# A change to a kernel

A Trainium2 kernel in Tile for eight cores. Each change is traced through the code before it is run; then its result is given, and at the end why.

## The inputs

From the reference program:

~~~python
kernel_name = 'mk_cond_resid_d1_seqx_r2_f8b336'
_drawn_inputs = setup_float32
def setup_float32(seed: int=0):
    np.random.seed(seed)
    _w = jnp.asarray
    def _rec_inputs():
        import jax
        import jax.numpy as jnp
        _rk = jax.random.key(0)
        x = -0.000125 + 0.9999 * jax.random.normal(jax.random.fold_in(_rk, 1), (4, 1024, 1024), jnp.float32)
        _lenS = 1024 - jax.random.randint(jax.random.fold_in(_rk, 7), (4,), 0, max(1, 1024 // 4) + 1, jnp.int32)
        _lenS2 = 1024 - jax.random.randint(jax.random.fold_in(_rk, 8), (4,), 0, max(1, 1024 // 4) + 1, jnp.int32)
        cond_2048 = 7.82532e-05 + 0.0100527 * jax.random.normal(jax.random.fold_in(_rk, 11), (4, 1024), jnp.float32)
        return (x, cond_2048)
    x, cond_2048 = _rec_inputs()
    def _L0_cond_setup():
        import jax, jax.numpy as jnp
        import numpy as np
        NUM_BLOCKS = 8
        NUM_LAYERS = 4
        EPS = 1e-06
        key = jax.random.key(0)
        ks = jax.random.split(key, 6)
        B, S, H = (4, 2048, 1024)
        inputs = jax.random.normal(ks[0], (B, S, H), dtype=jnp.float32)
        query_vectors = jax.random.normal(ks[1], (NUM_LAYERS, H), dtype=jnp.float32) * 0.01
        lim = float(np.sqrt(6.0 / (H + H)))
        Wk = jax.random.uniform(ks[2], (H, H), minval=-lim, maxval=lim, dtype=jnp.float32)
        Wo = jax.random.uniform(ks[3], (H, H), minval=-lim, maxval=lim, dtype=jnp.float32)
        rms_weight = jnp.ones((H,), dtype=jnp.float32)
        ln_gamma = jnp.ones((H,), dtype=jnp.float32)
        ln_beta = jnp.zeros((H,), dtype=jnp.float32)
        return {'inputs': inputs, 'layer_idx': 1, 'rms_weight': rms_weight, 'query_vectors': query_vectors, 'Wk': Wk, 'Wo': Wo, 'ln_gamma': ln_gamma, 'ln_beta': ln_beta}
    _L0_cond_all = _L0_cond_setup()
    _L0_cond_in = {k: v for k, v in _L0_cond_all.items() if k in ('rms_weight', 'Wk', 'Wo', 'ln_gamma', 'ln_beta')}
    del _L0_cond_all
    return {'x': x, 'cond_2048': cond_2048, 'L0_cond_rms_weight': _L0_cond_in['rms_weight'], 'L0_cond_Wk': _L0_cond_in['Wk'], 'L0_cond_Wo': _L0_cond_in['Wo'], 'L0_cond_ln_gamma': _L0_cond_in['ln_gamma'], 'L0_cond_ln_beta': _L0_cond_in['ln_beta']}
def setup_float32(seed=0):
    import zlib
    import numpy as np
    out = dict(_drawn_inputs(seed))
    spreads = {'L0_cond_rms_weight': (1.0, 0.6),
     'L0_cond_ln_gamma': (1.0, 0.2),
     'L0_cond_ln_beta': (0.0, 0.1)}
    factors = {}
    for name, (base, spread) in spreads.items():
        noise = np.random.default_rng([zlib.crc32(name.encode()), seed]).standard_normal(out[name].shape)
        drawn = base * np.exp(spread * noise) if base else spread * noise
        out[name] = jnp.asarray(drawn.astype(out[name].dtype))
    for name, factor in factors.items():
        out[name] = (out[name] * factor).astype(out[name].dtype)
    return out
def setup_inputs():
    return {k: jnp.asarray(v).astype(jnp.bfloat16) for k, v in setup_float32(0).items()}
~~~

## The kernel

This version passes the check below.

~~~python
from concourse import mybir, bass
from concourse.libnrt import ArmIdentity
from concourse.masks import make_identity
from concourse.kernels.custom_comms.operand import get_peer_info
AX8 = ("core_a", "core_b", "hbm")
BF = mybir.dt.bfloat16
F32 = mybir.dt.float32
ACT = mybir.ActivationFunctionType
ALU = mybir.AluOpType
AXL = mybir.AxisListType
POOL = mybir.EngineType.Pool
SP = mybir.EngineType.SP
H = 1024
R8 = 8
CH = 8
def input_shard_spec():
    return {
        "x": (None, AX8, None),
        "L0_cond_Wk": (AX8, None),
        "L0_cond_Wo": (AX8, None),
    }
def kernel(tc, ins, outs):
    nc = tc.nc
    x, out = ins["x"], outs[0]
    phys = {ArmIdentity(k, n=128).logical: ArmIdentity(k, n=128).pa for k in range(128)}
    groups = [[0], [1], [2, 3]]
    HALF = [slice(0, 512), slice(512, 1024)]
    def send_mask(info):
        mask = info.peer_dma_mask
        return mask
    def after(inst, dep):
        tc.add_manual_dep(
            inst.ins, dep.ins.name,
            mybir.DependencyInfo(mybir.DependencyClass.Sync, mybir.DependencyReason.DATA),
            reason="keep the DMA engines free for the exchange",
        )
    with (
        tc.sbuf_pool(name="sb", bufs=1) as sb,
        tc.tile_pool(name="ps", bufs=1, space=bass.MemoryType.PSUM) as ps,
        tc.tile_pool(name="ps_s", bufs=2, space=bass.MemoryType.PSUM) as ps_s,
        tc.manual_schedule(),
    ):
        xs = [sb.tile([128, H], BF, name=f"x{b}") for b in range(4)]
        wk = [sb.tile([128, 512], BF, name=f"wk{h}") for h in range(2)]
        wo = [sb.tile([128, 512], BF, name=f"wo{h}") for h in range(2)]
        rq = sb.tile([8, 2, 128], BF, name="rq")
        gam = sb.tile([128, H], BF, name="gam")
        bet = sb.tile([128, H], BF, name="bet")
        nc.sync.dma_start(out=xs[0][:], in_=x[0])
        for h in range(2):
            nc.sync.dma_start(out=wk[h][:], in_=ins["L0_cond_Wk"][:, HALF[h]])
        nc.sync.dma_start(out=rq[:, 0], in_=ins["L0_cond_rms_weight"][:].rearrange("(r p) -> r p", p=128))
        nc.sync.dma_start(out=rq[:, 1], in_=ins["cond_2048"][1].rearrange("(r p) -> r p", p=128))
        for h in range(2):
            nc.sync.dma_start(out=wo[h][:], in_=ins["L0_cond_Wo"][:, HALF[h]])
        nc.scalar.preload_act_table_set("natural_log_exp_and_others")
        zero = sb.tile([128, 512], BF, name="zero")
        nc.vector.memset(zero[:], 0.0)
        ones_c = sb.tile([128, 1], BF, name="ones_c")
        nc.vector.memset(ones_c[:], 1.0)
        inv_h = sb.tile([128, 128], BF, name="inv_h")
        nc.vector.memset(inv_h[:], 1.0 / H)
        ones_r = sb.tile([32, 128], BF, name="ones_r")
        nc.vector.memset(ones_r[:], 1.0)
        eps = sb.tile([128, 1], F32, name="eps")
        nc.vector.memset(eps[:], 1e-6)
        ident = sb.tile([128, 128], BF, name="ident")
        make_identity(nc, ident[:])
        ident32 = sb.tile([32, 32], F32, name="ident32")
        make_identity(nc, ident32[:])
        def per_group(name, shape, dt):
            return [sb.tile(shape(len(g)), dt, name=f"{name}{i}") for i, g in enumerate(groups)]
        bl = per_group("bl", lambda nb: [128, nb * CH], BF)
        ball = per_group("ball", lambda nb: [128, R8, nb * CH], BF)
        stl = per_group("stl", lambda nb: [128, 16 * nb], BF)
        stall = per_group("stall", lambda nb: [128, R8, 16 * nb], BF)
        pwl = per_group("pwl", lambda nb: [8 * nb, 128], BF)
        pwall = per_group("pwall", lambda nb: [8 * nb, R8, 128], BF)
        res0 = [sb.tile([128, 512], BF, name=f"res0_{h}") for h in range(2)]
        res = [None] + [sb.tile([128, H], BF, name=f"res{b}") for b in range(1, 4)]
        early = tuple(range(1, 8))
        pairs = {(5, 0): 6, (3, 0): 7, (1, 1): 2, (5, 1): 6, (3, 1): 7}
        rcv = [[]] + [[None] + [sb.tile([128, H], BF, name=f"rcv{b}_{r}") for r in range(1, 8)] for b in range(1, 4)]
        rch = {}
        for h in range(2):
            for r in early:
                if (r, h) in pairs:
                    rcp = sb.tile([128, 2, 512], BF, name=f"rcp{r}_{h}")
                    rch[r, h], rch[pairs[r, h], h] = rcp[:, 0], rcp[:, 1]
                    rch[r, h, "pair"] = rcp[:]
                elif (r, h) not in rch:
                    rch[r, h] = sb.tile([128, 512], BF, name=f"rch{r}_{h}")[:]
        xb = [sb.tile([128, H], BF, name=f"xb{b}") for b in range(4)]
        wkT = [sb.tile([128, 4, 128], BF, name=f"wkT{h}") for h in range(2)]
        woT = [sb.tile([128, 4, 128], BF, name=f"woT{h}") for h in range(2)]
        rwq = sb.tile([8, 128], BF, name="rwq")
        rwqT = sb.tile([128, 8], BF, name="rwqT")
        pwTl = sb.tile([128, 10], BF, name="pwTl")
        nc.vector.memset(pwTl[:, 0:1], 0.5)
        nc.vector.memset(pwTl[:, 9:10], 1.0)
        pwTall = sb.tile([128, R8, 10], BF, name="pwTall")
        x0T = [sb.tile([128, 4, 128], BF, name=f"x0T{h}") for h in range(2)]
        gram = [sb.tile([8, 9], BF, name=f"gram{k}") for k in range(2)]
        xsq = sb.tile([128, H], BF, name="xsq")
        qx = sb.tile([128, 1], F32, name="qx")
        warm = ps.tile([128, 512], F32, name="warm", tag="A0")
        for _ in range(5):
            nc.tensor.matmul(warm[:], zero[:, 0:128], zero[:], start=True, stop=True)
        nc.tensor.matmul(warm[:, 0:128], zero[:, 0:128], zero[:, 0:128], start=True, stop=True)
        shared = [t[:] for t in ball + stall + pwall + [pwTall]]
        seconds = {(s, h) for (_, h), s in pairs.items()}
        shared += [t[:] for bb in rcv for t in bb[1:]]
        shared += [t for k, t in rch.items() if len(k) == 3 or (k not in pairs and k not in seconds)]
        with tc.collective(replica_groups=[list(range(8))], shared_outs=shared, sems=10 + 1 + 2 + 7 * 4 + 7) as cc:
            sem_b, sem_s, sem_p = cc.sems[0:3], cc.sems[3:6], cc.sems[6:9]
            sem_pT, told = cc.sems[9:11]
            sent = {8: cc.sems[11], 16: cc.sems[12]}
            it = iter(cc.sems[13:])
            sem_t = [[None] + [next(it) for _ in range(7)] for b in range(4)]
            sem_h = {r: next(it) for r in early}
            def bcast(dst, src, sem):
                cc.remote_dma_broadcast_einops(
                    dst[:], src[:], remote_sem=sem, local_sem=told, repeat="R p f -> S p R f")
                if src is not pwl[-1]:
                    told_inc(src)
                cc.wait_inc(sem, 16, acquire=[dst[:]])
            def told_inc(src, block=False):
                cc.wait_inc(
                    told, nc.gpsimd.remote_dma_broadcast_local_sem_inc, acquire_for_writing=[src[:]],
                    block_collective=block)
            def sums_mm(i, pb, which):
                for k in which:
                    for c in range(CH):
                        nc.tensor.matmul(
                            pb[:, k * CH + c: k * CH + c + 1],
                            xs[groups[i][k]][:, c * 128:(c + 1) * 128], ones_c[:], start=True, stop=True)
            def busy(into, count, width):
                for _ in range(count):
                    nc.tensor.matmul(into[:, 512 - width:512], zero[:, 0:128], zero[:, 0:width], start=True, stop=True)
            def transpose(w, h):
                pt = ps.tile([128, 4, 128], BF, name="pt", tag=f"C{h}")
                for c in range(4):
                    nc.tensor.transpose(pt[:, c, :], w[h][:, c * 128:(c + 1) * 128], ident[:])
                return pt
            def bview(i):
                return ball[i][:].rearrange("p r (b c) -> p c (r b)", c=CH)
            def keys_mm(i):
                pk = ps_s.tile([128, 8 * len(groups[i])], F32, name="pk", tag="sm")
                for c in range(CH):
                    nc.tensor.matmul(pk[:], wkT[c // 4][:, c % 4, :], bview(i)[:, c], start=(c == 0), stop=(c == CH - 1))
                return pk
            def key_stats(i, pk):
                n = 8 * len(groups[i])
                if i == 0:
                    op = nc.vector.tensor_copy(out=stl[i][:, n:2 * n], in_=pk[:])
                    nc.scalar.activation(out=stl[i][:, 0:n], in_=pk[:], func=ACT.Square)
                else:
                    nc.scalar.activation(out=stl[i][:, 0:n], in_=pk[:], func=ACT.Square)
                    op = nc.scalar.copy(out=stl[i][:, n:2 * n], in_=pk[:])
                bcast(stall[i], stl[i], sem_s[i])
                return op
            def stats_mm(i):
                n = 8 * len(groups[i])
                m = 128 if i == 0 else n
                psq = ps_s.tile([128, 512], F32, name="psq", tag="sm")
                pdot = ps.tile([128, 512], F32, name="pdot", tag="B0")
                for r in range(R8):
                    nc.tensor.matmul(psq[0:m, 0:n], inv_h[:, 0:m], stall[i][:, r, 0:n], start=(r == 0), stop=(r == R8 - 1))
                for r in range(R8):
                    nc.tensor.matmul(
                        pdot[0:m, 0:n], rwqT[:, r:r + 1].to_broadcast([128, m]), stall[i][:, r, n:2 * n],
                        start=(r == 0), stop=(r == R8 - 1))
                return psq[0:m, 0:n], pdot[0:m, 0:n]
            def pw_mm(i):
                pool, tag = (ps, "C0") if i == 0 else (ps_s, "sm")
                pp = pool.tile([8 * len(groups[i]), 128], F32, name="pp", tag=tag)
                for c in range(CH):
                    nc.tensor.matmul(pp[:], bview(i)[:, c], woT[c // 4][:, c % 4, :], start=(c == 0), stop=(c == CH - 1))
                return pp
            def pw_copy(i, pp):
                if i < 2:
                    return nc.vector.tensor_copy(out=pwl[i][:], in_=pp[:])
                return nc.scalar.copy(out=pwl[i][:], in_=pp[:])
            def pw_bcast(i):
                bcast(pwall[i], pwl[i], sem_p[i])
            class Softmax:
                def __init__(self, i):
                    self.i, self.nb = i, len(groups[i])
                    self.n = n = 8 * self.nb
                    nb = self.nb
                    m = self.m = 128 if i == 0 else n
                    self.lnv = sb.tile([m, n], F32, name=f"lnv{i}")
                    self.rst = sb.tile([m, n], F32, name=f"rst{i}")
                    self.s = sb.tile([m, 8, nb], F32, name=f"s{i}")
                    self.nm = sb.tile([m, nb], F32, name=f"nm{i}")
                    self.e = sb.tile([m, 8, nb], F32, name=f"e{i}")
                    self.es = sb.tile([m, nb], F32, name=f"es{i}")
                    self.ej = sb.tile([n, 8, nb], F32, name=f"ej{i}")
                    self.w = sb.tile([n, nb], BF, name=f"w{i}")
                def rstd(self, pst):
                    self.pst = pst
                    nc.scalar.activation(out=self.lnv[:], in_=pst[0], func=ACT.Ln, bias=eps[0:self.m, 0:1])
                    nc.scalar.activation(out=self.rst[:], in_=self.lnv[:], func=ACT.Exp, scale=-0.5)
                def score(self):
                    nc.vector.tensor_tensor(
                        out=self.s[:].rearrange("n j b -> n (j b)"), in0=self.pst[1], in1=self.rst[:],
                        op=ALU.mult)
                def top(self):
                    nc.vector.tensor_reduce(
                        out=self.nm[:], in_=self.s[:].rearrange("n j b -> n b j"), axis=AXL.X, op=ALU.max, negate=True)
                def exp(self, k=0):
                    nc.scalar.activation(
                        out=self.e[:, :, k], in_=self.s[:, :, k], func=ACT.Exp, bias=self.nm[:, k:k + 1],
                        accum_out=self.es[:, k:k + 1])
                def own(self, k=0):
                    idv = ident32[0:self.n, 0:self.n].rearrange("n (j b) -> n j b", b=self.nb)
                    nc.vector.scalar_tensor_tensor(
                        out=self.ej[:, :, k], in0=self.e[0:self.n, :, k], scalar=self.es[0:self.n, k:k + 1],
                        in1=idv[:, :, k], op0=ALU.mult, op1=ALU.mult, accum_out=self.w[:, k:k + 1])
                    return self.w[:, k:k + 1].to_broadcast([self.n, 128])
                def total(self, k=0):
                    nc.vector.reciprocal(self.es[:, k:k + 1], self.es[:, k:k + 1])
                def row(self):
                    wb = sb.tile([self.m, 8], BF, name=f"wb{self.i}")
                    nc.vector.tensor_scalar(
                        out=wb[:], in0=self.e[:, :, 0], scalar1=self.es[:, 0:1], scalar2=None, op0=ALU.mult)
                    wr = sb.tile([self.m, 9], F32, name=f"wr{self.i}")
                    nc.vector.tensor_copy(out=wr[:, 1:9], in_=wb[:])
                    return wr
            def y_tiles(b):
                return [ps.tile([128, 512], F32, name=f"y{h}", tag=f"{'AC'[b % 2]}{h}") for h in range(2)]
            def y_half(b, y, h):
                nc.tensor.matmul(y[h][:], ident[:], xs[b][:, HALF[h]], start=True, stop=False)
            def y_x(b):
                y = y_tiles(b)
                for h in range(2):
                    y_half(b, y, h)
                return y
            def affine(dst, row, h, dep):
                after(nc.sync.dma_start(out=dst[:, HALF[h]], in_=ins[row][HALF[h]].partition_broadcast(128)), dep)
            def xb_half(h):
                nc.vector.tensor_tensor(
                    out=xb[0][:, HALF[h]], in0=xs[0][:, HALF[h]], in1=bet[:, HALF[h]], op=ALU.add)
            def xb_add(b, cols=slice(0, H)):
                nc.gpsimd.tensor_tensor(out=xb[b][:, cols], in0=xs[b][:, cols], in1=bet[:, cols], op=ALU.add)
            def p_half(i, y, lh, h):
                pwf = pwall[i][:].rearrange("n r f -> n (r f)")
                nc.tensor.matmul(y[h][:], lh, pwf[:, HALF[h]], start=False, stop=True)
            def p_mm(i, y, lh):
                for h in range(2):
                    p_half(i, y, lh, h)
            class Rows:
                def __init__(self, b, y):
                    self.b, self.y = b, y
                    self.mv = sb.tile([128, 2], F32, name=f"mv{b}")
                    self.rs = sb.tile([128, 1], F32, name=f"rs{b}")
                    self.nmr = sb.tile([128, 1], F32, name=f"nmr{b}")
                    self.negm = None
                    self.z = [sb.tile([128, 512], BF, name=f"z{b}_{h}") for h in range(2)]
                    self.dst = [res0[h][:] if b == 0 else res[b][:, HALF[h]] for h in range(2)]
                def stats(self):
                    bn = sb.tile([128, 2, 6], F32, name=f"bn{self.b}")
                    for h in range(2):
                        nc.vector.bn_stats(out=bn[:, h], in_=self.y[h][:])
                    nc.vector.bn_aggr(out=self.mv[:], in_=bn[:].rearrange("p a b -> p (a b)"))
                def stats_by_products(self, pu, wr):
                    acc = sb.tile([128, 9], F32, name="acc")
                    exx = sb.tile([128, 1], F32, name="exx")
                    self.negm = wr[:, 0:1]
                    nc.vector.tensor_scalar(
                        out=self.negm, in0=pu[:, 0:1], scalar1=-2.0 / H, scalar2=None, op0=ALU.mult)
                    nc.vector.scalar_tensor_tensor(
                        out=acc[:], in0=pu[:, 0:9], scalar=2.0 / H, in1=wr[:], op0=ALU.mult, op1=ALU.mult,
                        accum_out=exx[:])
                    nc.scalar.activation(out=self.mv[:, 1:2], in_=exx[:], func=ACT.Relu, bias=qx[:, 0:1])
                def rstd(self):
                    lv = sb.tile([128, 1], F32, name=f"lv{self.b}")
                    nc.scalar.activation(out=lv[:], in_=self.mv[:, 1:2], func=ACT.Ln, bias=eps[:, 0:1])
                    nc.scalar.activation(out=self.rs[:], in_=lv[:], func=ACT.Exp, scale=-0.5)
                def centre(self):
                    mean, op = (self.mv[:, 0:1], ALU.subtract) if self.negm is None else (self.negm, ALU.add)
                    nc.vector.scalar_tensor_tensor(
                        out=self.z[0][:], in0=self.y[0][:], scalar=mean, in1=gam[:, HALF[0]], op0=op, op1=ALU.mult)
                def shift(self):
                    if self.negm is None:
                        nc.vector.tensor_scalar(
                            out=self.nmr[:], in0=self.mv[:, 0:1], scalar1=self.rs[:, 0:1], scalar2=-1.0,
                            op0=ALU.mult, op1=ALU.mult)
                    else:
                        nc.scalar.activation(out=self.nmr[:], in_=self.negm, func=ACT.Identity, scale=self.rs[:, 0:1])
                def first(self):
                    nc.vector.scalar_tensor_tensor(
                        out=self.dst[0], in0=self.z[0][:], scalar=self.rs[:, 0:1], in1=xb[self.b][:, HALF[0]],
                        op0=ALU.mult, op1=ALU.add)
                def norm(self, h=1):
                    nc.scalar.activation(
                        out=self.z[h][:], in_=self.y[h][:], func=ACT.Identity, scale=self.rs[:, 0:1], bias=self.nmr[:, 0:1])
                def gain(self, h=1):
                    nc.vector.tensor_tensor(out=self.z[h][:], in0=self.z[h][:], in1=gam[:, HALF[h]], op=ALU.mult)
                def second(self, h=1):
                    nc.vector.tensor_tensor(out=self.dst[h], in0=self.z[h][:], in1=xb[self.b][:, HALF[h]], op=ALU.add)
            def send(b, h=0):
                for arm in tc.SwitchCoreId([POOL], n=128):
                    r = arm.logical % 8
                    base = arm.logical - r
                    if r == 0:
                        for s in range(1, 8):
                            inc = send_mask(get_peer_info(phys[base + s], arm.pa)).bit_count()
                            if b == 0:
                                cc.wait_inc(sem_h[s] if h else sem_t[0][s], inc, acquire=[rch[s, h]])
                            else:
                                cc.wait_inc(sem_t[b][s], inc, acquire=[rcv[b][s][:]])
                        continue
                    info = get_peer_info(arm.pa, phys[base])
                    if b == 0:
                        dst, src, sem = rch[r, h], res0[h][:], sem_h[r] if h else sem_t[0][r]
                    else:
                        dst, src, sem = rcv[b][r][:], res[b][:], sem_t[b][r]
                    mask = send_mask(info)
                    cc.remote_dma(
                        dst, src, remote_sem=sem, local_sem=sent[mask.bit_count()], pid=info.peer_pid,
                        routing_id=info.peer_routing_id, dma_engine_mask=mask)
                    cc.wait_inc(
                        sent[mask.bit_count()], mask.bit_count(), acquire_for_writing=[src], block_collective=b == 3)
            pb0 = ps_s.tile([128, CH], F32, name="pb", tag="sm")
            sums_mm(0, pb0, [0])
            busy(warm, 1, 192)
            bl0 = nc.vector.tensor_copy(out=bl[0][:], in_=pb0[:])
            bcast(ball[0], bl[0], sem_b[0])
            after(nc.sync.dma_start(out=xs[1][:], in_=x[1]), bl0)
            affine(bet, "L0_cond_ln_beta", 0, bl0)
            nc.gpsimd.tensor_tensor(out=rwq[:], in0=rq[:, 0], in1=rq[:, 1], op=ALU.mult)
            nc.scalar.activation(out=xsq[:], in_=xs[0][:], func=ACT.Square, scale=1.0 / 32, accum_out=qx[:])
            pt = transpose(wk, 0)
            nc.vector.tensor_copy(out=wkT[0][:], in_=pt[:])
            pt = ps.tile([128, 2, 128], BF, name="pt", tag="C1")
            for c in range(2):
                nc.tensor.transpose(pt[:, c, :], wk[1][:, c * 128:(c + 1) * 128], ident[:])
            nc.scalar.copy(out=wkT[1][:, 0:2], in_=pt[:])
            pt = ps.tile([128, 2, 128], BF, name="pt", tag="B0")
            for c in range(2):
                nc.tensor.transpose(pt[:, c, :], wk[1][:, (c + 2) * 128:(c + 3) * 128], ident[:])
            nc.vector.tensor_copy(out=wkT[1][:, 2:4], in_=pt[:])
            busy(warm, 1, 128)
            prw = ps_s.tile([128, 8], BF, name="prw", tag="sm")
            nc.tensor.transpose(prw[:], rwq[:], ident[0:8, 0:8])
            pk = keys_mm(0)
            pt0 = transpose(wo, 0)
            pt1 = transpose(wo, 1)
            px = [ps.tile([128, 4, 128], BF, name=f"px{h}", tag=f"B{h}") for h in range(2)]
            for c in range(CH):
                nc.tensor.transpose(px[c // 4][:, c % 4], xs[0][:, c * 128:(c + 1) * 128], ident[:])
            y = y_tiles(0)
            y_half(0, y, 0)
            kq = key_stats(0, pk)
            affine(gam, "L0_cond_ln_gamma", 0, kq)
            nc.scalar.copy(out=woT[0][:], in_=pt0[:])
            nc.vector.tensor_copy(out=woT[1][:], in_=pt1[:])
            rw = nc.vector.tensor_copy(out=rwqT[:], in_=prw[:])
            affine(bet, "L0_cond_ln_beta", 1, rw)
            affine(gam, "L0_cond_ln_gamma", 1, rw)
            nc.vector.tensor_copy(out=x0T[0][:], in_=px[0][:])
            nc.scalar.copy(out=x0T[1][:], in_=px[1][:])
            sm = [Softmax(i) for i in range(3)]
            ppT = ps_s.tile([128, 8], F32, name="ppT", tag="sm")
            for c in range(CH):
                nc.tensor.matmul(ppT[:], woT[c // 4][:, c % 4, :], bview(0)[:, c], start=(c == 0), stop=(c == CH - 1))
            nc.vector.tensor_copy(out=pwTl[:, 1:9], in_=ppT[:])
            bcast(pwTall, pwTl, sem_pT)
            pst = stats_mm(0)
            pb = ps_s.tile([128, CH], F32, name="pb", tag="sm")
            sums_mm(1, pb, [0])
            pp = pw_mm(0)
            sm[0].rstd(pst)
            xb_half(0)
            sm[0].score()
            after(nc.sync.dma_start(out=xs[2][:], in_=x[2]), nc.vector.tensor_copy(out=bl[1][:], in_=pb[:]))
            bcast(ball[1], bl[1], sem_b[1])
            sm[0].top()
            pu = ps.tile([128, 16], F32, name="pu", tag="B0")
            pgr = ps.tile([8, 16], F32, name="pgr", tag="B1")
            for r in range(R8):
                nc.tensor.matmul(
                    pgr[:, 0:9], pwTall[:, r, 1:9], pwTall[:, r, 1:10], start=(r == 0), stop=(r == R8 - 1))
            for r in range(R8):
                nc.tensor.matmul(pu[:, 0:9], x0T[r // 4][:, r % 4], pwTall[:, r, 0:9], start=(r == 0), stop=False)
            sm[0].exp()
            pw_copy(0, pp)
            pw_bcast(0)
            nc.vector.tensor_scalar(out=gram[0][:], in0=pgr[:, 0:9], scalar1=0.5, scalar2=None, op0=ALU.mult)
            sm[0].total()
            nc.vector.scalar_tensor_tensor(
                out=gram[1][:], in0=pgr[:, 0:9], scalar=0.5, in1=gram[0][:], op0=ALU.mult, op1=ALU.subtract)
            lh = sm[0].own()
            wr = sm[0].row()
            pk = keys_mm(1)
            kq = key_stats(1, pk)
            after(nc.sync.dma_start(out=xs[3][:], in_=x[3]), kq)
            for k in range(2):
                nc.tensor.matmul(pu[:, 0:1], lh, gram[k][:, 8:9], start=False, stop=False)
                nc.tensor.matmul(pu[:, 1:9], lh, gram[k][:, 0:8], start=False, stop=(k == 1))
            p_half(0, y, lh, 0)
            y_half(0, y, 1)
            p_half(0, y, lh, 1)
            xb_add(1, HALF[0])
            rows = Rows(0, y)
            rows.stats_by_products(pu, wr)
            y = y_tiles(1)
            pst = stats_mm(1)
            pp = pw_mm(1)
            for h in range(2):
                y_half(1, y, h)
            idle = ps.tile([128, 512], F32, name="idle", tag="B1")
            busy(idle, 1, 512)
            pb = ps_s.tile([128, 2 * CH], F32, name="pb", tag="sm")
            sums_mm(2, pb, [0, 1])
            rows.rstd()
            rows.shift()
            sm[1].rstd(pst)
            rows.centre()
            rows.norm()
            rows.first()
            send(0, 0)
            sm[1].score()
            pw_copy(1, pp)
            pw_bcast(1)
            sm[1].top()
            xb_half(1)
            sm[1].exp()
            sm[1].total()
            rows.gain()
            lh = sm[1].own()
            rows.second()
            send(0, 1)
            p_mm(1, y, lh)
            busy(idle, 3, 512)
            nc.scalar.copy(out=bl[2][:], in_=pb[:])
            bcast(ball[2], bl[2], sem_b[2])
            xb_add(1, HALF[1])
            rows = Rows(1, y)
            rows.stats()
            pk = keys_mm(2)
            key_stats(2, pk)
            rows.rstd()
            pp = pw_mm(2)
            pw_copy(2, pp)
            pw_bcast(2)
            y_next = y_x(2)
            pst = stats_mm(2)
            for b in range(1, 4):
                if b > 1:
                    rows = Rows(b, y)
                    rows.stats()
                    rows.rstd()
                rows.centre()
                rows.shift()
                rows.norm()
                rows.first()
                if b == 1:
                    sm[2].rstd(pst)
                    xb_add(2)
                rows.gain()
                if b == 1:
                    sm[2].score()
                rows.second()
                if b == 1:
                    sm[2].top()
                    sm[2].exp(0)
                    sm[2].exp(1)
                if b < 3:
                    y = y_next
                    sm[2].total(b - 1)
                    lh = sm[2].own(b - 1)
                    p_mm(2, y, lh)
                if b == 3:
                    told_inc(pwl[-1], block=True)
                send(b)
                if b == 1:
                    xb_add(3)
                    y_next = y_x(3)
        def store(dst, src):
            nc.sync.dma_start(out=dst, in_=src)
        def rows_of(b, r, cols=slice(0, H), other=None):
            if other is None:
                return out[b, r * 128:(r + 1) * 128, cols]
            return out[b].rearrange("(n p) c -> p n c", p=128)[:, r:other + 1:other - r, cols]
        def pair(r, h):
            return rows_of(0, r, HALF[h], pairs[r, h]), rch[r, h, "pair"]
        order = (1, 2, 4, 5, 3, 6, 7)
        stores = [(rows_of(0, 0, HALF[0]), res0[0][:])]
        stores += [(rows_of(0, r, HALF[0]), rch[r, 0]) for r in (1, 2, 4)]
        stores += [(rows_of(0, 0, HALF[1]), res0[1][:])]
        stores += [pair(5, 0), pair(3, 0), pair(1, 1)]
        stores += [(rows_of(0, 4, HALF[1]), rch[4, 1])]
        stores += [pair(5, 1), pair(3, 1)]
        stores += [(rows_of(b, r), (rcv[b][r] if r else res[b])[:]) for b in range(1, 4) for r in (0,) + order]
        for part in (stores[:-4], stores[-4:]):
            for arm in tc.SwitchCoreId([SP], n=128):
                if arm.logical % 8 == 0:
                    for each in part:
                        store(*each)
            if part[-1] is not stores[-1]:
                nc.sync.keepalive_nop([nc.sync.lower_ap(t) for t in [t[:] for t in ball + stall + pwall + [pwTall]] + [src for _, src in part]])
~~~

## The check

Each version is built for the chip and then run in the instruction-level simulator with its race detector on. The run must end, and the outputs must be finite and agree with the reference within bounds. A version can fail by a data race, a semaphore race, a deadlock, NaN or inf, wrong values, a read of memory that it has not written, or a refusal by the build. The simulator fills memory that was never written with NaN and refuses most reads of bytes that still belong to an earlier tile. Tile gives a tile its slot at its first write; tiles of one tag take their slots in the order in which the code first writes them, while other ready work may be reordered; a deadlock over slots is found when the kernel is built.

## Change 1, to the kernel above

~~~diff
--- before.py
+++ after.py
@@ -94,6 +94,8 @@
         wkT = [sb.tile([128, 4, 128], BF, name=f"wkT{h}") for h in range(2)]
         woT = [sb.tile([128, 4, 128], BF, name=f"woT{h}") for h in range(2)]
         rwq = sb.tile([8, 128], BF, name="rwq")
+        neg_half = sb.tile([128, 1], F32, name="neg_half")
+        nc.gpsimd.memset(neg_half[:], -0.5)
         rwqT = sb.tile([128, 8], BF, name="rwqT")
         pwTl = sb.tile([128, 10], BF, name="pwTl")
         nc.vector.memset(pwTl[:, 0:1], 0.5)
@@ -274,9 +276,8 @@
                         accum_out=exx[:])
                     nc.scalar.activation(out=self.mv[:, 1:2], in_=exx[:], func=ACT.Relu, bias=qx[:, 0:1])
                 def rstd(self):
-                    lv = sb.tile([128, 1], F32, name=f"lv{self.b}")
-                    nc.scalar.activation(out=lv[:], in_=self.mv[:, 1:2], func=ACT.Ln, bias=eps[:, 0:1])
-                    nc.scalar.activation(out=self.rs[:], in_=lv[:], func=ACT.Exp, scale=-0.5)
+                    nc.gpsimd.scalar_tensor_tensor(
+                        out=self.rs[:], in0=self.mv[:, 1:2], scalar=1e-6, in1=neg_half[:], op0=ALU.add, op1=ALU.pow)
                 def centre(self):
                     mean, op = (self.mv[:, 0:1], ALU.subtract) if self.negm is None else (self.negm, ALU.add)
                     nc.vector.scalar_tensor_tensor(
~~~

### Trace

1. The diff, in order.
   - Hunk 1 adds `neg_half`, a `[128, 1]` F32 SBUF tile from `sb`, and a GpSimd `memset` of it to -0.5. It takes no semaphore, PSUM bank or shared tag.
   - Hunk 2 replaces the body of `Rows.rstd`. The tile `lv{b}` and two ScalarE activations (`Ln` with bias `eps`, then `Exp` with scale -0.5) go. One GpSimd `scalar_tensor_tensor` comes: `in0=self.mv[:, 1:2]`, immediate `scalar=1e-6`, `in1=neg_half[:]`, `op0=ALU.add`, `op1=ALU.pow`, output `self.rs[:]`.

2. Arithmetic. With in0 = v, the new form gives (v + 1e-6) ** (-0.5). The old form gave exp(-0.5 · ln(v + 1e-6)), with `eps` memset to 1e-6. The operand order `(in0 op0 scalar) op1 in1` is the one that `centre` uses: `(y - mean) * gam`. The base is therefore the variance and the exponent is -0.5, not the reverse. The values agree up to rounding.

3. Can the base be negative or zero? For b = 0, `self.mv[:, 1:2]` is written by `nc.scalar.activation(... func=ACT.Relu, bias=qx[:, 0:1])`, so it is at least 0, and adding 1e-6 keeps it positive. For b = 1..3 it comes from `bn_aggr`, whose column 1 is a variance of rows with spread near 1. The power is finite in every trip.

4. Who writes each operand first? `neg_half` is written once, in the setup before `sm` or `Rows` exist, under that name in the enclosing scope, so the method sees it as a closure. `mv` is written in `stats_by_products` for b = 0 and in `stats` for b = 1, 2, 3. The calls run `rows.stats_by_products(pu, wr)` then `rows.rstd()`; `rows.stats()` then `rows.rstd()` for b = 1; and inside the loop the same order under `if b > 1`. No read precedes its write.

5. Legality on GpSimd. Shapes are `[128,1]`, F32, all in SBUF: `mv`, `neg_half` and `rs` come from `sb`. The bar on GpSimd touching PSUM is not met, since the PSUM tile `y` is read by `bn_stats` on VectorE, not here. Does GpSimd accept `scalar_tensor_tensor` with `pow`? The Trainium skill does not say; it describes the engine as running software kernels dispatched by opcode. The printed lines show only `tensor_tensor` and `memset`-like work there, so this point stays open.

6. Synchronisation of the new edges. ScalarE or VectorE writes `mv`, GpSimd reads it, and `rs` goes to VectorE (`first`, `shift`) and ScalarE (`norm`, `shift` for b = 0). All are tracked tiles, and Tile draws the semaphores for them, crossing engines as it does for `xb_add`. GpSimd to GpSimd: `neg_half` written by one Pool instruction and read by another uses the same partitions, hence the same Q7 core, so the cross-core staleness hazard does not arise.

7. Could the Pool queue stall in a cycle? It also carries `bcast`, `send`, and `cc.wait_inc`, under `tc.manual_schedule()`. For b = 0, `rows.rstd()` follows `bcast(ball[1]...)`, `bcast(stall[1]...)` and `xb_add(1, HALF[0])`, and precedes `send(0, 0)`, which needs `first` and hence `rs`. The rstd needs `exx`, from `pu`, from `pwTall` and `lh`; these come from exchanges issued earlier.
   - For b = 1, `rstd` comes after `bcast(stall[2])` inside `key_stats(2, pk)` and before `pw_bcast(2)`. Its input needs `p_mm(1, y, lh)`, fed by `pwall[1]`, issued before. `y_next` and `stats_mm(2)` follow and are not among its inputs.
   - For b = 3, `rstd` precedes `told_inc(pwl[-1], block=True)` and `send(3)`. Its `stats` needs `y` from `p_mm(2, y, lh)` in trip b = 2, with `pwall[2]` already under way.
   In each trip the Pool waits on work whose own exchanges stand ahead of it.

8. A blocking wait ahead of rstd? `send(b)` blocks the collective only at `b == 3`, and `told_inc` blocks only for the last. Neither stands ahead of an `rstd`. The `SwitchCoreId([POOL])` arms of `send(0, 0)` are on the same engine; the rstd precedes them in program order, outside any arm.

9. Removed work. `lv` had no other reader, and `eps` still serves `Softmax.rstd`. The table set `natural_log_exp_and_others` still serves `Ln` and `Exp` there. `rs` has one writer per b.

10. Space: one `[128, 1]` F32 tile added, four removed, so SBUF does not grow.

11. Forecast: a pass. The riskiest new access is the Pool instruction reading `mv` and writing `rs` between exchanges; its inputs depend only on earlier-issued broadcasts, and `send` sits after it. The remaining doubt is whether the build takes `pow` in this form on GpSimd.

Verdict before the run: it passes the check (chance of passing: 77 in 100).

### Result

The version was refused by the build.

~~~text
ValueError: I-506: Engine Pool is invalid for TensorScalarPtr instruction. Must be DVE. A scalar_tensor_tensor runs only on the Vector engine (DVE), and the compiler refuses the program. Use nc.vector.scalar_tensor_tensor
~~~

## Trying a fix

Step 5 left open whether GpSimd takes `scalar_tensor_tensor` with `pow`; the message answers the first half. It refuses engine Pool for the `TensorScalarPtr` instruction that a `scalar_tensor_tensor` becomes, before any operator or value matters. Hunk 2 put that call into `Rows.rstd` as `nc.gpsimd.scalar_tensor_tensor`; every other printed `scalar_tensor_tensor` is on `nc.vector`, so no second place needs mending. A repair has to keep (v + 1e-6) ** (-0.5) on GpSimd without the fused form. `xb_add` and `rwq` show `nc.gpsimd.tensor_tensor` accepted, and `eps` already holds 1e-6 per partition. One `tensor_tensor` can add `eps`, and a second can raise the sum to `neg_half`. Moving the call to VectorE would give up the change's choice of engine.

~~~diff
--- before.py
+++ after.py
@@ -277,6 +277,7 @@
                     nc.scalar.activation(out=self.mv[:, 1:2], in_=exx[:], func=ACT.Relu, bias=qx[:, 0:1])
                 def rstd(self):
-                    nc.gpsimd.scalar_tensor_tensor(
-                        out=self.rs[:], in0=self.mv[:, 1:2], scalar=1e-6, in1=neg_half[:], op0=ALU.add, op1=ALU.pow)
+                    lv = sb.tile([128, 1], F32, name=f"lv{self.b}")
+                    nc.gpsimd.tensor_tensor(out=lv[:], in0=self.mv[:, 1:2], in1=eps[:], op=ALU.add)
+                    nc.gpsimd.tensor_tensor(out=self.rs[:], in0=lv[:], in1=neg_half[:], op=ALU.pow)
                 def centre(self):
                     mean, op = (self.mv[:, 0:1], ALU.subtract) if self.negm is None else (self.negm, ALU.add)
~~~

Both instructions take the two-tensor form already accepted on GpSimd, with `[128, 1]` F32 operands in SBUF and equal start partitions. Tile orders the write of `lv` before its read. The base stays positive and `rs` keeps its value. The tile `lv{b}` returns at its old size, and `neg_half` is one small tile more. The remaining risk is a refusal of `pow` in a GpSimd `tensor_tensor`, which the first refusal could have hidden. Chance of passing: 78 in 100.

The patched version passed the check.

The run confirms that GpSimd takes two F32 `tensor_tensor` calls here, one of them with `ALU.pow`, and that the outputs stay within bounds; the patched version was not run on a chip. The patch cures the fault for the check. It keeps the step on Pool and `neg_half` in use, and gives up the single fused instruction and the removal of `lv`. Issuing the fused call on `nc.vector` was not run.

## Why change 1 failed

The rule comes from the build's message: a `scalar_tensor_tensor` is accepted on the Vector engine alone. Calling it through `nc.gpsimd` fixes the engine, so no operand could have saved it. Before the change, `Rows.rstd` used two ScalarE activations and had no such instruction, while `own`, `centre`, `first`, `stats_by_products` and the `gram[1]` line issued theirs on `nc.vector`.

On a chip. The build refuses this version, so no program exists and nothing reaches a chip.

The trace in hindsight. Step 5 went wrong. It asked "Does GpSimd accept `scalar_tensor_tensor` with `pow`?", found no answer, and left the point open, yet the forecast still made a pass likely. Memory and dtype were checked for the operands, but not whether the engine takes the instruction. The step joined two separate questions: the message settles the engine for the fused form, and the patched version shows that `pow` in a `tensor_tensor` is accepted on GpSimd.

The printed code gave a hint, not a proof: all of its earlier `scalar_tensor_tensor` calls are on `nc.vector`, while the printed arithmetic calls on `nc.gpsimd` are `tensor_tensor`.

Step 7 is wrong to count every `cc.wait_inc` as work on the Pool queue. By default the call only declares a coming count and executes nothing; only the calls with `block_collective` true, in `told_inc(pwl[-1], block=True)` and in `send(3)`, run as Pool waits.

Step 10 holds for the change as made. The patched version restores the `lv` tiles, so there `neg_half` is a net addition. The build stopped before steps 2 and 6 to 8 could be tested. The patched version then passed with the same arithmetic and with Pool work at the same places, which bears out those steps' conclusions for that version, in the simulator.

To carry over. When a change moves an arithmetic instruction to the GpSimd queue, check that the builder allows that very instruction on Pool, apart from its operands and ALU operations: a `scalar_tensor_tensor` is refused there, and the work can be split into instructions that Pool takes, such as the two `tensor_tensor` calls here, or stay on another engine, as the two ScalarE activations did before the change.
